# A change to a kernel

A Trainium2 kernel in raw Bass. Each change is traced through the code before it is run; then its result is given, and at the end why.

## The inputs

From the reference program:

~~~python
kernel_name = 'mk_adj_preln_d2_adj_256_6cda51'
~~~

The reference program's inputs, by name, type and shape:

~~~text
x: float32 [8, 2048, 256]
adj: int32 [2048, 2048]
L0_gnn_Wq: float32 [256, 256]
L0_gnn_bq: float32 [256]
L0_gnn_Wk: float32 [256, 256]
L0_gnn_bk: float32 [256]
L0_gnn_Wv: float32 [256, 256]
L0_gnn_bv: float32 [256]
L0_gnn_Wo: float32 [256, 256]
L0_gnn_bo: float32 [256]
L0_gnn_gamma: float32 [256]
L0_gnn_beta: float32 [256]
L1_gnn_W: float32 [256, 256]
L1_gnn_a: float32 [512, 1]
~~~

## The kernel

This version passes the check below. Parts that the changes do not touch are left out, as marked.

~~~python
from contextlib import ExitStack
import concourse.bass as bass
from concourse import mybir
F32 = mybir.dt.float32
F16 = mybir.dt.float16
BF16 = mybir.dt.bfloat16
U8 = mybir.dt.uint8
I32 = mybir.dt.int32
ALU = mybir.AluOpType
ACT = mybir.ActivationFunctionType
AX_X = mybir.AxisListType.X
RMAX = bass.bass_isa.ReduceOp.max
P = 128
EPS = 1e-5
CLIP = 10.0
EXP_HI = 22026.465794806718
EXP_LO = 4.5399929762484854e-05
SLOPE = 0.2
R_CAP = 100.0
CREDIT = 16
def gnn_two_layers(nc, x, adj_t, wq_t, bq, wk_t, bk, wv_t, bv, wo_t, bo, gamma, beta, w1, a1, out):
    B, N, F = x.shape
    G = 512
    T = G // P
    NG = N // G
    NB = N // P
    KB = F // P
    DH = 64
    HEADS = F // DH
    PAIRS = HEADS // 2
    CHUNK = 256
    CH = N // CHUNK
    CB = CHUNK // P
    SLOTS = CH * PAIRS
    UNITS = 2 * SLOTS
    HALF = SLOTS // 2
    CHH = CH // 2
    PROJ = 6
    W1C = F + 2
    TURNS = 7
    HC = F + 1
    kq_d = nc.dram_tensor("kq_scratch", (B + 1, 4, F, N), F16, kind="Internal").ap()
    x1_d = nc.dram_tensor("x1_scratch", (B, N, F), F32, kind="Internal").ap()
    s1_d = nc.dram_tensor("s1_scratch", (B, NB, P), F32, kind="Internal").ap()
    inv_d = nc.dram_tensor("inv_scratch", (B, NG, 2, P, HEADS * CHH * G // P), F32, kind="Internal").ap()
    def rows(t, b, g):
        return t[b, bass.ds(g * G, G), :].rearrange("(t p) f -> p t f", p=P)
    with ExitStack() as ctx:
        def sb(name, shape, dt):
            return ctx.enter_context(nc.sbuf_tensor(name, shape, dt))
        def pb(name, shape):
            return ctx.enter_context(nc.psum_tensor(name, shape, F32))
        def sem(name):
            return ctx.enter_context(nc.semaphore(name))
        mask = sb("mask", [P, NB, N], U8)
        no_nb = sb("no_nb", [P, N], BF16)
        wqkv = [sb(f"w_{n}", [P, 2, KB, F], F16) for n in "qkv"]
        w1s = sb("w1s", [P, 2, KB, W1C], F16)
        wo = sb("wo", [P, KB, F], F32)
        bias_qk = sb("bias_qk", [P, 2, KB], F32)
        bv_b = sb("bv_b", [P, F], F32)
        bo_b = sb("bo_b", [P, F], F32)
        gamma_b = sb("gamma_b", [P, F], F32)
        beta_b = sb("beta_b", [P, F], F32)
        ident = sb("ident", [P, P], F32)
        pick = sb("pick", [P, 32 + CHH], F32)
        ones_bf = sb("ones_bf", [P, P], BF16)
        minus_half = sb("minus_half", [P, T], F32)
        exp_lo = sb("exp_lo", [P, 1], F32)
        ks = sb("ks", [P, HEADS, N], F16)
        v = sb("v", [P, NB, F], F32)
        h2 = sb("h2", [P, NB, HC], F32)
        nums = sb("nums", [P, SLOTS, G], F32)
        xg = [nums[:, 2 * i:2 * i + 2, :].rearrange("p a (t f) -> p (a t) f", f=F) for i in range(2)]
        hg = nums[:, 4:6, :].rearrange("p a (t f) -> p (a t) f", f=F)
        ln = [sb(f"ln{i}", [P, 11 * T], F32) for i in range(2)]
        kept = sb("kept", [P, NG, 2 * T], F32)
        limits = sb("limits", [P, 3, CB, G], F32)
        limit = [limits[:, i, :, :] for i in range(3)]
        lim_h = limits[:, :, :, :].rearrange("p i c n -> p i (c n)")
        ht = [t.rearrange("p a n -> p (a n)").bitcast(F16).rearrange("p (s n) -> p s n", s=2)
              for t in (lim_h[:, 0:1, :], nums[:, 6:8, :])]
        qs = sb("qs", [P, 2, HEADS, G], F16)
        probs = sb("probs", [P, 4, CB * G], F32)
        kq_s = [t.rearrange("p a n -> p (a n)").bitcast(F16).rearrange("p (i k n) -> p i k n", i=4, k=KB)
                for t in (lim_h[:, 1:3, :], probs[:, 0:2, :], lim_h[:, 1:3, :], nums[:, 12:16, :])]
        presum = sb("presum", [P, 4, G], F32)
        den_s = sb("den_s", [P, G], F32)
        den_r = sb("den_r", [P, HEADS * CHH * G // P], F32)
        inv_b = sb("inv_b", [P, PAIRS, CHH, G], F32)
        acc = sb("acc", [P, PAIRS, G], F32)
        ctx_t = sb("ctx_t", [P, PAIRS, G], F32)
        tg = sb("tg", [P, T, F], F32)
        xbg = sb("xbg", [P, T, F], F32)
        x1g = sb("x1g", [P, T, F], F32)
        h1t = sb("h1t", [P, 2, KB, G], F16)
        s12 = sb("s12", [P, 2, NB], F32)
        lt = sb("lt", [P, 11 * T], F32)
        kept_t = sb("kept_t", [P, 2 * T], F32)
        mx = sb("mx", [P, 2], F32)
        s1t = sb("s1t", [NB, P], F32)
        s2m = sb("s2m", [P, NB], F32)
        b12 = sb("b12", [P, 2, NB], F32)
        hs, hs_r = (x1g[:, :, :].rearrange("p t f -> p (t f)")[:, i * HC:(i + 1) * HC] for i in range(2))
        hs3 = sb("hs3", [P, 3, HC], BF16)
        x1t = inv_b[:, 0, 0:2, :].rearrange("p a (t f) -> p (a t) f", f=F)
        og = inv_b[:, 0, 2:4, :].rearrange("p a (t f) -> p (a t) f", f=F)
        rden = sb("rden", [P, T], F32)
        rvec = probs[:, 2:4, :].rearrange("p a n -> p (a n)")
        prob1 = probs[:, 0:2, :].rearrange("p a (c n) -> p (a c) n", c=CB)
        scaled = presum
        ps_s = [pb(f"ps_s{i}", [P, CB * G]) for i in range(2)]
        ps_n = [pb(f"ps_n{i}", [P, G]) for i in range(2)]
        ps_d = pb("ps_d", [P, G])
        ps_x = pb("ps_x", [P, G])
        kq_ps = [ps_n[0][:, :], ps_n[1][:, :], ps_s[1][:, 0:G], ps_s[1][:, G:2 * G]]
        acc1 = [ps_s[t // 2][:, G * (t % 2):G * (t % 2) + HC] for t in range(T)]
        const_in = sem("const_in")
        wst_in = [sem(f"wst_in{i}") for i in range(2)]
        wst_used = sem("wst_used")
        adj_in = [sem(f"adj_in{i}") for i in range(2)]
        adj_used = sem("adj_used")
        pool_set = sem("pool_set")
        mask_bf_ready = sem("mask_bf_ready")
        count_done = sem("count_done")
        setup_done = sem("setup_done")
        step = sem("step")
        x_in = [sem(f"x_in{i}") for i in range(2)]
        var_a = sem("var_a")
        inv_a = sem("inv_a")
        stats_a = sem("stats_a")
        h_ready = sem("h_ready")
        h_turned = sem("h_turned")
        ht_hi = sem("ht_hi")
        ht_ready = sem("ht_ready")
        proj_ready = sem("proj_ready")
        kq_hi = sem("kq_hi")
        kq_ready = sem("kq_ready")
        kq_out = [sem(f"kq_out{i}") for i in range(2)]
        v_ready = sem("v_ready")
        ks_in = sem("ks_in")
        q_in = [sem(f"q_in{i}") for i in range(PAIRS)]
        limit_ready = sem("limit_ready")
        scores_ready = sem("scores_ready")
# ... lines 145 to 147 left out
        num_ready = sem("num_ready")
        den_sum = sem("den_sum")
        num_taken = sem("num_taken")
        den_taken = sem("den_taken")
        den_in = sem("den_in")
        inv_ready = sem("inv_ready")
        inv_out = sem("inv_out")
        inv_in = [sem(f"inv_in{i}") for i in range(PAIRS)]
        divided = sem("divided")
        normed = sem("normed")
        tail_in = sem("tail_in")
        kept_ready = sem("kept_ready")
        tail_h = sem("tail_h")
        residual_ready = sem("residual_ready")
        tail_mm = sem("tail_mm")
        tail_taken = sem("tail_taken")
        var_t = sem("var_t")
        inv_t = sem("inv_t")
        centred = sem("centred")
        x1_ready = sem("x1_ready")
        x1_out = sem("x1_out")
        var_u = sem("var_u")
        inv_u = sem("inv_u")
        stats_u = sem("stats_u")
        h1_ready = sem("h1_ready")
        h1t_hi = sem("h1t_hi")
        s1_turned = sem("s1_turned")
# ... lines 175 to 192 left out
        counted = [
            chain_a, chain_t, chain_u, chain_d, chain_s, *x_in, var_a, inv_a, stats_a, h_ready,
            h_turned, ht_hi, ht_ready, proj_ready, kq_hi, kq_ready, *kq_out, v_ready, ks_in, *q_in, limit_ready,
            scores_ready, exp_ready, probs_ready, presum_ready, num_ready, num_taken, den_sum, den_taken, den_in, inv_ready, inv_out, *inv_in,
            divided, normed, tail_in, kept_ready, tail_h, residual_ready, tail_mm, tail_taken, var_t, inv_t, centred, x1_ready, x1_out, var_u, inv_u,
            stats_u, h1_ready, h1t_hi, s1_turned, s1_taken, s1_out, s2_max, s2_all, s2m_ready, b12_ready, *s1_in, s1_cap, r_ready,
            hs_ready, scaled_ready, prob1_ready, prob1_used, agg_ready, x1_in, out_ready, out_done,
        ]
        block = ctx.enter_context(nc.Block())
        BETWEEN = [
# ... lines 203 to 210 left out
        PROJECT = [x for x in BETWEEN if x[0] in ("stats", "shift", "norm", "turn", "high", "low", "make", "take")]
        LATE = [(w, n) for n in range(sum(w == "make" for w, _ in BETWEEN), NG * PROJ) for w in ("make", "take")]
        R_PARTS = ((0, G), (G, N))
        def halfs_slots(half):
            return [HALF * half + PAIRS * c + p for p in range(PAIRS) for c in range(CHH)]
        DIVIDE_FIRST = dict(zip(range(11, SLOTS), (halfs_slots(0)[i:j] for i, j in ((0, 1), (1, 3), (3, 5), (5, 7), (7, 8)))))
        DIVIDE_SECOND = dict(zip(range(3, 7), (halfs_slots(1)[i:i + 2] for i in range(0, HALF, 2))))
        def hold(eng):
            eng.nop(nofuse=True)
        wst = [xg[0][:, 0:KB, :], xg[1][:, 0:KB, :]]
        a1_b = [hg[:, i, :] for i in range(2)]
        adj_st = [probs[:, 2 * i:2 * i + 2, :].rearrange("p a n -> p (a n)").bitcast(I32) for i in range(2)]
        mask_bf = [presum[:, 2 * i:2 * i + 2, :].rearrange("p a n -> p (a n)").bitcast(BF16) for i in range(2)]
        @block.sync
        def _(sp):
            for s in counted:
                sp.sem_inc(s, CREDIT)
            def load_const(dst, src):
                sp.dma_start(dst, src).then_inc(const_in, 16)
            load_const(wo[:, :, :], wo_t.rearrange("(k p) o -> p k o", p=P))
            for i, t in enumerate((bq, bk)):
                with nc.allow_non_contiguous_dma(reason="one small column per partition"):
                    load_const(bias_qk[:, i, :], t.rearrange("(k p) -> p k", p=P))
            for dst, t in ((bv_b, bv), (bo_b, bo), (gamma_b, gamma), (beta_b, beta)):
                load_const(dst[:, :], t.rearrange("(a f) -> a f", a=1).to_broadcast([P, F]))
            for i in range(2):
                load_const(a1_b[i], a1[i:i + 1, :].to_broadcast([P, F]))
            for i, w in enumerate((wq_t, wk_t, wv_t, w1)):
                if i >= 2:
                    sp.wait_ge(wst_used, i - 1)
                sp.dma_start(wst[i % 2], w.rearrange("(k p) o -> p k o", p=P)).then_inc(wst_in[i % 2], 16)
            for c in range(NB):
                if c >= 2:
                    sp.wait_ge(adj_used, c - 1)
                sp.dma_start(adj_st[c % 2], adj_t[c * P:(c + 1) * P, :]).then_inc(adj_in[c % 2], 16)
            sp.wait_ge(setup_done, 1)
            def load_x(b, g, gi):
                if g >= 2:
                    sp.wait_ge(h_ready, gi - 1 + CREDIT)
                sp.dma_start(xg[g % 2], rows(x, b, g)).then_inc(x_in[g % 2], 16)
            def store_projected(b, g, gi):
                sp.wait_ge(kq_ready, 4 * gi + 4 + CREDIT)
                sp.dma_start(kq_d[b, :, :, bass.ds(g * G, G)].rearrange("i (k p) n -> p (i k) n", p=P),
                             kq_s[g][:, :, :, :].rearrange("p i k n -> p (i k) n")).then_inc(kq_out[min(g, 1)], 16)
            def load_q(b, g, pair):
                for half in range(2):
                    for h in (2 * pair, 2 * pair + 1):
                        sp.dma_start(qs[half * DH:(half + 1) * DH, :, h, :],
                                     kq_d[b, 2:4, h * DH:(h + 1) * DH, bass.ds(g * G, G)]
                                     .rearrange("i d n -> d i n")).then_inc(q_in[pair], 16)
            def load_tail(b, g, gi):
                sp.wait_ge(x1_ready, gi + CREDIT)
                sp.dma_start(xbg[:, :, :], rows(x, b, g)).then_inc(tail_in, 16)
            def store_x1(b, g, gi):
                sp.wait_ge(x1_ready, gi + 1 + CREDIT)
                sp.dma_start(rows(x1_d, b, g), x1g[:, :, :]).then_inc(x1_out, 16)
            def spread(b, g, gi, half):
                hg_i = 2 * gi + half
                sp.wait_ge(den_taken, hg_i + 1 + CREDIT)
                hold(sp)
                sp.wait_ge(inv_ready, hg_i + CREDIT)
                hold(sp)
                sp.wait_ge(inv_out, 16 * hg_i + CREDIT)
                rows_h = P // HEADS
                for h in range(HEADS):
                    sp.dma_start(den_r[rows_h * h:rows_h * (h + 1), :], den_s[32 * h:32 * h + CHH, :]
                                 .rearrange("c (i n) -> c i n", i=rows_h // CHH)).then_inc(den_in, 16)
                sp.wait_ge(inv_ready, hg_i + 1 + CREDIT)
                sp.dma_start(inv_d[b, g, half, :, :], den_r[:, :]).then_inc(inv_out, 16)
                sp.wait_ge(normed, SLOTS * gi + HALF * half + CREDIT)
                hold(sp)
                sp.wait_ge(inv_out, 16 * (hg_i + 1) + CREDIT)
                for h in range(HEADS):
                    sp.dma_start(inv_b[h % 2 * DH:(h % 2 + 1) * DH, h // 2, :, :],
                                 inv_d[b, g, half, rows_h * h:rows_h * (h + 1), :]
                                 .rearrange("r n -> (r n)").rearrange("(a c n) -> a c n", a=1, c=CHH)
                                 .to_broadcast([DH, CHH, G])).then_inc(inv_in[h // 2], 16)
            def store_out(b, g, gi):
                sp.wait_ge(out_ready, 4 * gi + 4 + CREDIT)
                sp.dma_start(rows(out, b, g), og[:, :, :]).then_inc(out_done, 16)
            def finish_projection(b, n, g0):
                store_projected(b, NG - 1, g0 + NG - 1)
                sp.wait_ge(kq_out[0], 16 * n + CREDIT)
                hold(sp)
                sp.wait_ge(kq_out[1], 16 * (NG - 1) * n + CREDIT)
                hold(sp)
                for part in range(2):
                    sp.dma_start(ks[part * DH:(part + 1) * DH, :, :],
                                 kq_d[b, part, :, :].rearrange("(h d) n -> d h n", d=DH)).then_inc(ks_in, 16)
                for pair in range(PAIRS):
                    load_q(b, 0, pair)
            load_x(0, 0, 0)
# ... lines 303 to 309 left out
            with sp.Fori(0, B) as b:
                sp.wait_ge(out_done, 16 * NG * b + CREDIT)
                hold(sp)
                spread(b, 0, NG * b, 0)
                with sp.Fori(1, NG) as g:
                    gi = NG * b + g
                    for pair in range(PAIRS):
                        sp.wait_ge(scores_ready, UNITS * gi - 2 * (PAIRS - 1 - pair) + CREDIT)
                        load_q(b, g, pair)
                    load_tail(b, g - 1, gi - 1)
# ... lines 320 to 326 left out
                sp.wait_ge(normed, SLOTS * gl + HALF + CREDIT)
                hold(sp)
                load_x(nb, 0, g0)
                load_x(nb, 1, g0 + 1)
# ... lines 331 to 339 left out
                sp.wait_ge(s1_out, 16 * (b + 1) + CREDIT)
                sp.wait_ge(x1_out, 16 * (NG * b + NG) + CREDIT)
                hold(sp)
                for i, (at, to) in enumerate(R_PARTS):
                    sp.dma_start(rvec[:, at:to], s1_d[b, at // P:to // P, :].rearrange("m p -> (m p)")
# ... lines 345 to 352 left out
        def work_views(work):
            return (work[:, 0:6 * T].rearrange("p (t s) -> p t s", t=T), work[:, 6 * T:8 * T].rearrange("p (t s) -> p t s", t=T),
                    work[:, 8 * T:9 * T], work[:, 9 * T:10 * T], work[:, 10 * T:11 * T])
        def variances(dve, src, work, done, chain, n):
            st, mv, var, _, _ = work_views(work)
            for t in range(T):
                last = nc.vector.bn_stats(st[:, t, :], src[:, t, :])
            last.then_inc(chain, 1)
            dve.wait_ge(chain, n + 1 + CREDIT)
            hold(dve)
            for t in range(T):
                last = nc.vector.bn_aggr(mv[:, t, :], st[:, t:t + 1, :])
            last.then_inc(chain, 1)
            dve.wait_ge(chain, n + 2 + CREDIT)
            nc.vector.tensor_scalar(var, mv[:, :, 1], EPS, None, ALU.add).then_inc(done, 1)
        def inverse_deviations(work, inv, done):
            var = work_views(work)[2]
            nc.gpsimd.tensor_tensor(inv, var, minus_half[:, :], ALU.pow).then_inc(done, 1)
        def shifts(work, inv, shift, done):
            mv = work_views(work)[1]
            nc.vector.scalar_tensor_tensor(out=shift, in0=mv[:, :, 0], scalar=-1.0, in1=inv,
                                           op0=ALU.mult, op1=ALU.mult).then_inc(done, 1)
        def norm_args(inv, shift, t):
            return dict(scale=inv[:, t:t + 1], bias=shift[:, t:t + 1])
        @block.gpsimd
        def _(pool):
            nc.gpsimd.memset(ident[:, :], 0.0).then_inc(pool_set, 1)
            pool.wait_ge(pool_set, 1)
            nc.gpsimd.affine_select(out=ident[:, :], in_=ident[:, :], compare_op=ALU.not_equal, fill=1.0,
                                    base=0, pattern=[[-1, P]], channel_multiplier=1).then_inc(pool_set, 1)
            nc.gpsimd.memset(minus_half[:, :], -0.5)
            nc.gpsimd.memset(h2[:, :, F:HC], 1.0).then_inc(pool_set, 1)
            pool.wait_ge(const_in, 16 * 9)
            pool.wait_ge(setup_done, 1)
            def deviations_a(gi, g):
                pool.wait_ge(var_a, gi + 1 + CREDIT)
                pool.wait_ge(pool_set, 3)
                pool.wait_ge(kept_ready, gi - NG + 1 + CREDIT)
                inverse_deviations(ln[g % 2], kept[:, g, 0:T], inv_a)
            def tail_step(gi, s):
                if s == RESIDUAL:
                    pool.wait_ge(tail_h, gi + 1 + CREDIT)
                    for t in range(T):
                        nc.gpsimd.tensor_tensor(tg[:, t, :], tg[:, t, :], bo_b[:, :], ALU.add)
                    for t in range(T):
                        last = nc.gpsimd.tensor_tensor(xbg[:, t, :], xbg[:, t, :], beta_b[:, :], ALU.add)
                    last.then_inc(residual_ready, 1)
                if s == VAR_T:
                    pool.wait_ge(var_t, gi + 1 + CREDIT)
                    inverse_deviations(lt, work_views(lt)[3], inv_t)
                if s == VAR_U:
                    pool.wait_ge(var_u, gi + 1 + CREDIT)
                    inverse_deviations(lt, work_views(lt)[3], inv_u)
            RESIDUAL, VAR_T, VAR_U = 5, 9, 11
            def attend(gi, g, tail):
                for s in range(SLOTS):
                    if tail:
                        tail_step(gi - 1, s)
                    for u in (2 * s, 2 * s + 1):
                        pool.wait_ge(probs_ready, UNITS * gi + u + 1 + CREDIT)
                        pool.wait_ge(den_sum, CH * gi + s // PAIRS + CREDIT)
                        nc.gpsimd.tensor_tensor(presum[:, u % 4, :], probs[:, u % 4, 0:G],
                                                probs[:, u % 4, G:2 * G], ALU.add).then_inc(presum_ready, 1)
            for task, g in PROJECT:
                if task == "stats":
                    deviations_a(g, g)
            with pool.Fori(0, B) as b:
                attend(NG * b, 0, False)
                with pool.Fori(1, NG) as g:
                    attend(NG * b + g, g, True)
                for task, n in BETWEEN:
                    if task == "stats":
                        deviations_a(NG * b + NG + n, n)
                    if task in ("residual", "var", "var_u"):
                        tail_step(NG * b + NG - 1, dict(residual=RESIDUAL, var=VAR_T, var_u=VAR_U)[task])
                pool.wait_ge(s2_max, b + 1 + CREDIT)
                hold(pool)
                nc.gpsimd.partition_all_reduce(mx[:, 1:2], mx[:, 0:1], P, RMAX).then_inc(s2_all, 1)
        @block.vector
        def _(dve):
            steps = [0]
            def link(ins):
                steps[0] += 1
                ins.then_inc(step, 1)
                dve.wait_ge(step, steps[0])
            link(nc.vector.memset(pick[:, :], 0.0))
            link(nc.vector.memset(pick[:, CHH - 1::CHH], 1.0))
            nc.vector.memset(exp_lo[:, :], EXP_LO)
            link(nc.vector.memset(ones_bf[:, :], 1.0))
            dve.wait_ge(const_in, 16 * 9)
            for i in range(4):
                dve.wait_ge(wst_in[i % 2], 16 * (i // 2 + 1))
                if i < 3:
                    dst, src = wqkv[i], wst[i % 2]
                else:
                    ext = tg[:, 0:3, :].rearrange("p t f -> p (t f)")[:, 0:KB * W1C].rearrange("p (k c) -> p k c", k=KB)
                    prod = x1g[:, 0:2 * KB, :]
                    for k in range(KB):
                        nc.vector.tensor_copy(ext[:, k, 0:F], wst[1][:, k, :])
                        for j in range(2):
                            last = nc.vector.tensor_tensor(prod[:, 2 * k + j, :], wst[1][:, k, :], a1_b[j], ALU.mult)
                    link(last)
                    for k in range(KB):
                        last = nc.vector.tensor_reduce(ext[:, k, F:F + 2], prod[:, 2 * k:2 * k + 2, :], AX_X, ALU.add)
                    link(last)
# ... lines 458 to 477 left out
            def stats(gi, g, xi):
                dve.wait_ge(x_in[g % 2], 16 * xi + CREDIT)
                dve.wait_ge(inv_a, gi - 1 + CREDIT)
                dve.wait_ge(stats_a, gi - 1 + CREDIT)
                variances(dve, xg[g % 2], ln[g % 2], var_a, chain_a, 2 * gi)
            def shift(gi, g):
                dve.wait_ge(inv_a, gi + 1 + CREDIT)
                shifts(ln[g % 2], kept[:, g, 0:T], kept[:, g, T:2 * T], stats_a)
            def low(gi, g):
                dve.wait_ge(ht_hi, gi + 1 + CREDIT)
                nc.vector.tensor_tensor(ht[g % 2][:, 1, :], ps_s[0][:, :], ht[g % 2][:, 0, :], ALU.subtract)\
                    .then_inc(ht_ready, 1)
# ... lines 490 to 500 left out
                                                   bv_b[:, :], ALU.add)
                last.then_inc(v_ready, 1)
            def bound(gi, u):
                dve.wait_ge(exp_ready, UNITS * gi + u + 1 + CREDIT)
                if u % HEADS == 0:
                    dve.wait_ge(limit_ready, CH * gi + u // HEADS + 1 + CREDIT)
                dve.wait_ge(presum_ready, UNITS * gi + u - 3 + CREDIT)
                dve.wait_ge(num_ready, SLOTS * gi + u // 2 - 1 + CREDIT)
                nc.vector.scalar_tensor_tensor(
                    out=probs[:, u % 4, :], in0=ps_s[u % 2][:, :], scalar=EXP_LO,
                    in1=limit[u // HEADS % 3][:, :, :].rearrange("p c n -> p (c n)"),
                    op0=ALU.max, op1=ALU.min).then_inc(probs_ready, 1)
            def invert(gi, half):
                dve.wait_ge(den_in, 64 * (2 * gi + half + 1) + CREDIT)
                nc.vector.reciprocal(den_r[:, :], den_r[:, :]).then_inc(inv_ready, 1)
            def divide(gi, slots):
                for s in slots:
                    c, p = s // PAIRS, s % PAIRS
                    dve.wait_ge(inv_in[p], 32 * (2 * gi + c // CHH + 1) + CREDIT)
                    dve.wait_ge(num_taken, SLOTS * gi + s + 1 + CREDIT)
                    dst = acc[:, p, :] if c == 0 else nums[:, s, :]
                    nc.vector.tensor_tensor(dst, nums[:, s, :], inv_b[:, p, c % CHH, :], ALU.mult)\
                        .then_inc(divided, 1)
                for s in slots:
                    c, p = s // PAIRS, s % PAIRS
                    n = (halfs_slots(0) + halfs_slots(1)).index(s)
                    dve.wait_ge(divided, SLOTS * gi + n + 1 + CREDIT)
                    dve.wait_ge(normed, SLOTS * gi + n + CREDIT)
                    if c == 0:
                        dve.sem_inc(normed, 1)
                        continue
                    dst = ctx_t if c == CH - 1 else acc
                    nc.vector.tensor_tensor(dst[:, p, :], acc[:, p, :], nums[:, s, :], ALU.add).then_inc(normed, 1)
            def tail_add(gi, a):
                if a == 0:
                    dve.wait_ge(residual_ready, gi + 1 + CREDIT)
                dve.wait_ge(tail_mm, TURNS * gi + a + 1 + CREDIT)
                nc.vector.tensor_tensor(tg[:, 2 * a:2 * a + 2, :],
                                        ps_x[:, :].rearrange("p (t f) -> p t f", t=2),
                                        tg[:, 2 * a:2 * a + 2, :], ALU.add).then_inc(tail_taken, 1)
            def tail_var(gi):
                dve.wait_ge(tail_taken, TURNS * gi + 2 + CREDIT)
                variances(dve, tg, lt, var_t, chain_t, 2 * gi)
            def tail_x1(gi):
                dve.wait_ge(inv_t, gi + 1 + CREDIT)
                dve.wait_ge(x1_out, 16 * gi + CREDIT)
                _, mv, _, inv, _ = work_views(lt)
                for t in range(T):
                    last = nc.vector.scalar_tensor_tensor(out=tg[:, t, :], in0=tg[:, t, :], scalar=mv[:, t, 0:1],
                                                          in1=gamma_b[:, :], op0=ALU.subtract, op1=ALU.mult)
                last.then_inc(centred, 1)
                dve.wait_ge(centred, gi + 1 + CREDIT)
                for t in range(T):
                    last = nc.vector.scalar_tensor_tensor(out=x1g[:, t, :], in0=tg[:, t, :], scalar=inv[:, t:t + 1],
                                                          in1=xbg[:, t, :], op0=ALU.mult, op1=ALU.add)
                last.then_inc(x1_ready, 1)
            def tail_var_u(gi):
                dve.wait_ge(x1_ready, gi + 1 + CREDIT)
                variances(dve, x1g, lt, var_u, chain_u, 2 * gi)
            def tail_shift(gi):
                dve.wait_ge(inv_u, gi + 1 + CREDIT)
                shifts(lt, *work_views(lt)[3:5], stats_u)
            def tail_low(gi, k):
                dve.wait_ge(h1t_hi, KB * gi + k + 1 + CREDIT)
                nc.vector.tensor_tensor(h1t[:, 1, k, :], ps_x[:, :], h1t[:, 0, k, :], ALU.subtract)\
                    .then_inc(tail_taken, 1)
            def attend(gi, start, prev, more):
                if start:
                    bound(gi, 0)
                    bound(gi, 1)
                for s in range(SLOTS):
                    if prev:
                        finish_early(gi - 1, s)
                    if s + 1 < SLOTS:
                        bound(gi, 2 * s + 2)
                        bound(gi, 2 * s + 3)
                    elif more:
                        bound(gi + 1, 0)
# ... lines 579 to 584 left out
            def finish_early(gi, s):
                if s == 8:
                    tail_add(gi, 1)
                if s in (13, 14):
                    tail_low(gi, s - 13)
# ... lines 590 to 603 left out
            def aggregate(gi, mb):
                dve.wait_ge(scaled_ready, NB * gi + mb + 1 + CREDIT)
                if mb == 3:
                    dve.wait_ge(agg_ready, T * gi + CREDIT)
                else:
                    dve.wait_ge(prob1_used, (NB - 1) * gi + (mb - 2 if mb < 3 else mb - 3) + CREDIT)
                nc.vector.scalar_tensor_tensor(
                    out=prob1[:, mb % 4, :], in0=scaled[:, mb % 4, :], scalar=b12[:, 1, mb:mb + 1],
                    in1=mask[:, mb, bass.ds(self_g[0] * G, G)], op0=ALU.max, op1=ALU.mult).then_inc(prob1_ready, 1)
            self_g = [0]
            def emit(gi):
                dve.wait_ge(x1_in, 16 * (gi + 1) + CREDIT)
                dve.wait_ge(out_done, 16 * gi + CREDIT)
                for t in range(T):
                    dve.wait_ge(agg_ready, T * gi + t + 1 + CREDIT)
                    dve.wait_ge(out_ready, T * gi + t + CREDIT)
                    nc.vector.reciprocal(rden[:, t:t + 1], acc1[t][:, F:HC]).then_inc(chain_d, 1)
                    dve.wait_ge(chain_d, T * gi + t + 1 + CREDIT)
                    nc.vector.scalar_tensor_tensor(out=og[:, t, :], in0=acc1[t][:, 0:F], scalar=rden[:, t:t + 1],
                                                   in1=x1t[:, t, :], op0=ALU.mult, op1=ALU.add).then_inc(out_ready, 1)
            S_LINKS = 5
            def task_a(g0, b, task, n):
                if task == "stats":
                    stats(g0 + n, n, NG // 2 * b + n // 2 + 1)
                if task == "shift":
                    shift(g0 + n, n)
                if task == "low":
                    low(g0 + n, n)
                if task == "take":
                    project(g0 + n // PROJ, n // PROJ, n % PROJ)
            for task, n in PROJECT + LATE:
                task_a(0, 0, task, n)
            with dve.Fori(0, B) as b:
# ... lines 637 to 641 left out
                for task, n in BETWEEN:
# ... lines 643 to 657 left out
                    if task == "low_h":
                        tail_low(gl, n)
                dve.wait_ge(tail_taken, TURNS * (gl + 1) + CREDIT)
                nc.vector.tensor_reduce(mx[:, 0:1], s12[:, 1, :], AX_X, ALU.max).then_inc(s2_max, 1)
                dve.wait_ge(s1_turned, b + 1 + CREDIT)
# ... lines 663 to 673 left out
                def link_b(ins):
                    n[0] += 1
                    ins.then_inc(chain_s, 1)
                    dve.wait_ge(chain_s, S_LINKS * b + n[0] + CREDIT)
                def sum_features():
                    dve.wait_ge(x1_out, 16 * NG * (b + 1) + CREDIT)
                    link_b(nc.vector.tensor_reduce(hs[:, :], h2[:, :, :].rearrange("p m f -> p f m"), AX_X, ALU.add))
                    link_b(nc.vector.tensor_copy(hs3[:, 0, :], hs[:, :]))
                    link_b(nc.vector.tensor_tensor(hs_r[:, :], hs[:, :], hs3[:, 0, :], ALU.subtract))
                    link_b(nc.vector.tensor_copy(hs3[:, 1, :], hs_r[:, :]))
                    link_b(nc.vector.tensor_tensor(hs[:, :], hs_r[:, :], hs3[:, 1, :], ALU.subtract))
                    nc.vector.tensor_copy(hs3[:, 2, :], hs[:, :]).then_inc(hs_ready, 1)
# ... lines 686 to 699 left out
        def _(act):
            def norm(gi, g):
                act.wait_ge(stats_a, gi + 1 + CREDIT)
                act.wait_ge(h_turned, gi + CREDIT)
                for t in range(T):
                    last = nc.scalar.activation(hg[:, t, :], xg[g % 2][:, t, :], ACT.Relu, **norm_args(kept[:, g, 0:T], kept[:, g, T:2 * T], t))
                last.then_inc(h_ready, 1)
            def high(gi, g):
                act.wait_ge(h_turned, gi + 1 + CREDIT)
                act.wait_ge(proj_ready, PROJ * (gi - 1) + CREDIT)
                nc.scalar.copy(ht[g % 2][:, 0, :], ps_s[0][:, :]).then_inc(ht_hi, 1)
            def project(gi, g, i, n):
                if i >= 4:
                    return
                act.wait_ge(proj_ready, PROJ * gi + i + 1 + CREDIT)
                if g == 2 and i == 0:
                    act.wait_ge(kq_out[0], 16 * n + CREDIT)
                w, k = 1 - i // 2, i % 2
                nc.scalar.activation(kq_s[g][:, 2 * (i // 2), k, :], kq_ps[i], ACT.Identity,
                                     bias=bias_qk[:, w, k:k + 1]).then_inc(kq_hi, 1)
            def exp(gi, u):
                act.wait_ge(scores_ready, UNITS * gi + u + 1 + CREDIT)
                nc.scalar.activation(ps_s[u % 2][:, :], ps_s[u % 2][:, :], ACT.Exp, scale=DH ** -0.5).then_inc(exp_ready, 1)
            def take_num(gi, s):
                act.wait_ge(num_ready, SLOTS * gi + s + 1 + CREDIT)
                act.wait_ge(normed, SLOTS * gi - (HALF if s < HALF else 0) + CREDIT)
                nc.scalar.copy(nums[:, s, :], ps_n[s % 2][:, :]).then_inc(num_taken, 1)
            def take_den(gi, half):
                act.wait_ge(den_sum, CH * gi + CHH * (half + 1) + CREDIT)
                act.wait_ge(den_in, 64 * (2 * gi + half) + CREDIT)
                nc.scalar.copy(den_s[:, :], ps_d[:, :]).then_inc(den_taken, 1)
            def take_kept(gi, g):
                act.wait_ge(tail_h, gi + CREDIT)
                hold(act)
                nc.scalar.copy(kept_t[:, :].unsqueeze(1), kept[:, bass.ds(g, 1), :]).then_inc(kept_ready, 1)
            def renew_h(gi):
                act.wait_ge(tail_in, 16 * (gi + 1) + CREDIT)
                act.wait_ge(kept_ready, gi + 1 + CREDIT)
                act.wait_ge(tail_mm, TURNS * (gi - 1) + 4 + CREDIT)
                for t in range(T):
                    last = nc.scalar.activation(tg[:, t, :], xbg[:, t, :], ACT.Relu, **norm_args(kept_t[:, 0:T], kept_t[:, T:2 * T], t))
                last.then_inc(tail_h, 1)
            def rectify(gi):
                act.wait_ge(stats_u, gi + 1 + CREDIT)
                for t in range(T):
                    last = nc.scalar.activation(tg[:, t, :], x1g[:, t, :], ACT.Relu,
                                                **norm_args(*work_views(lt)[3:5], t))
                last.then_inc(h1_ready, 1)
            def tail_high(gi, k):
                act.wait_ge(tail_mm, TURNS * gi + 3 + k + CREDIT)
                nc.scalar.copy(h1t[:, 0, k, :], ps_x[:, :]).then_inc(h1t_hi, 1)
            def take_features(gi, g, a):
                act.wait_ge(tail_mm, TURNS * gi + 5 + a + CREDIT)
                hold(act)
                nc.scalar.copy(h2[:, bass.ds(T * g + 2 * a, 2), 0:F], ps_x[:, :].rearrange("p (t f) -> p t f", t=2))\
                    .then_inc(tail_taken, 1)
            def take_s(gi, g):
                act.wait_ge(tail_mm, TURNS * gi + 7 + CREDIT)
                hold(act)
                nc.scalar.copy(s12[:, :, bass.ds(T * g, T)], ps_x[:, 0:2 * T].rearrange("p (t c) -> p c t", c=2))\
                    .then_inc(tail_taken, 1)
            def tail_early(gi, g, s):
                if s == 15:
                    take_features(gi, g, 1)
            def tail_step(gi, g, s):
                if s == 3:
                    take_kept(gi, g)
                if s == 4:
                    renew_h(gi)
                if s == 11:
                    rectify(gi)
                if s in (12, 13):
                    tail_high(gi, s - 12)
                if s == 14:
                    take_features(gi, g, 0)
                if s == 15:
                    take_s(gi, g)
            def expand(gi, g, c):
                act.wait_ge(probs_ready, UNITS * gi + (HEADS * (c - 2) if c >= 3 else (-HEADS, 0, -2 * HEADS)[c]) + CREDIT)
                hold(act)
                nc.scalar.activation(limit[c % 3][:, :, :], mask[:, CB * c:CB * c + CB, bass.ds(g * G, G)],
                                     ACT.Identity, scale=EXP_HI - EXP_LO, bias=exp_lo[:, :]).then_inc(limit_ready, 1)
            def attend(gi, g, start, prev, more):
# ... lines 783 to 787 left out
                for s in range(SLOTS):
# ... lines 789 to 801 left out
                    c = s // 2 + 2
                    if s % 2 == 0 and c < CH:
                        expand(gi, g, c)
                    elif s % 2 == 0 and more:
                        expand(gi + 1, g + 1, c - CH)
                    if prev:
                        tail_step(gi - 1, g - 1, s)
            def scale(gi, g, mb):
                act.wait_ge(prob1_ready, NB * gi + max(mb - 3, 0) + CREDIT)
                hold(act)
                nc.scalar.activation(scaled[:, mb % 4, :], rvec[:, bass.ds(g * G, G)], ACT.Copy,
                                     scale=b12[:, 0, mb:mb + 1]).then_inc(scaled_ready, 1)
            def task_a(g0, b, task, n):
                if task == "norm":
                    norm(g0 + n, n)
                if task == "high":
                    high(g0 + n, n)
                if task == "take":
                    project(g0 + n // PROJ, n // PROJ, n % PROJ, b + 1)
# ... lines 821 to 823 left out
            with act.Fori(0, B) as b:
                act.wait_ge(kq_out[0], 16 * (b + 1) + CREDIT)
                act.wait_ge(kq_out[1], 16 * (NG - 1) * (b + 1) + CREDIT)
                hold(act)
                attend(NG * b, 0, True, False, True)
                with act.Fori(1, NG - 1) as g:
# ... lines 830 to 860 left out
        def _(pe):
            PARTS = ((0, 0), (0, 1), (1, 0))
# ... lines 863 to 872 left out
            def turn(gi, g):
                pe.wait_ge(h_ready, gi + 1 + CREDIT)
                pe.wait_ge(ht_ready, gi + CREDIT)
                if g == 0:
                    pe.wait_ge(probs_ready, UNITS * gi + CREDIT)
                for k in range(KB):
                    for t in range(T):
                        mm = nc.tensor.transpose(ps_s[0][:, k * G + t * P:k * G + (t + 1) * P],
                                                 hg[:, t, k * P:(k + 1) * P], ident[:, :])
                mm.then_inc(h_turned, 1)
            def project(gi, g, i):
# ... lines 884 to 888 left out
                if i < 4:
                    pe.wait_ge(kq_ready, 4 * gi + i - 3 + CREDIT)
                    w, fb = wqkv[1 - i // 2], i % 2
                    n = 0
                    for k in range(KB):
                        for a, c in PARTS:
                            mm = nc.tensor.matmul(kq_ps[i], w[:, a, k, fb * P:(fb + 1) * P], h[:, c, k * G:(k + 1) * G],
                                                  start=(n == 0), stop=(n == 3 * KB - 1))
                            n += 1
                    mm.then_inc(proj_ready, 1)
# ... lines 899 to 902 left out
                for t in range(2):
                    n = 0
                    for k in range(KB):
                        for a, c in PARTS:
                            at = k * G + (2 * (i - 4) + t) * P
                            mm = nc.tensor.matmul(ps_d[:, t * F:(t + 1) * F], h[:, a, at:at + P], wqkv[2][:, c, k, :],
                                                  start=(n == 0), stop=(n == 3 * KB - 1))
                            n += 1
                mm.then_inc(proj_ready, 1)
            def task_a(g0, task, n):
                if task == "turn":
                    turn(g0 + n, n)
                if task == "make":
                    project(g0 + n // PROJ, n // PROJ, n % PROJ)
            def score(gi, u):
                h, c = u % HEADS, u // HEADS
                if c == 0 and h % 2 == 0:
                    pe.wait_ge(q_in[h // 2], 64 * (gi + 1) + CREDIT)
                pe.wait_ge(probs_ready, UNITS * gi + u - 1 + CREDIT)
                for cb in range(CB):
                    for part in range(2):
                        mm = nc.tensor.matmul(ps_s[u % 2][:, cb * G:(cb + 1) * G],
                                              ks[:, h, (CB * c + cb) * P:(CB * c + cb + 1) * P],
                                              qs[:, part, h, :], start=(part == 0), stop=(part == 1))
                mm.then_inc(scores_ready, 1)
            def context(gi, s):
                c, p = s // PAIRS, s % PAIRS
                pe.wait_ge(probs_ready, UNITS * gi + 2 * s + 2 + CREDIT)
                pe.wait_ge(num_taken, SLOTS * gi + s - 1 + CREDIT)
                for cb in range(CB):
                    for h in range(2):
                        mm = nc.tensor.matmul(ps_n[s % 2][h * DH:(h + 1) * DH, :],
                                              v[:, CB * c + cb, (2 * p + h) * DH:(2 * p + h + 1) * DH],
                                              probs[:, (2 * s + h) % 4, cb * G:(cb + 1) * G],
                                              start=(cb == 0), stop=(cb == CB - 1))
                mm.then_inc(num_ready, 1)
            def denominator(gi, c):
                pe.wait_ge(presum_ready, UNITS * gi + HEADS * (c + 1) + CREDIT)
                if c % CHH == 0:
                    pe.wait_ge(den_taken, 2 * gi + c // CHH + CREDIT)
                for h in range(HEADS):
                    mm = nc.tensor.matmul(ps_d[32 * h:32 * (h + 1), :], pick[:, CHH - 1 - c % CHH:CHH + 31 - c % CHH],
                                          presum[:, h, :], start=(c % CHH == 0), stop=(c % CHH == CHH - 1),
                                          tile_position=(0, 32 * h))
                mm.then_inc(den_sum, 1)
            def tail_out(gi, a):
                if a == 0:
                    pe.wait_ge(normed, SLOTS * (gi + 1) + CREDIT)
                pe.wait_ge(tail_taken, TURNS * gi + a + CREDIT)
                for t in range(2):
                    for k in range(KB):
                        at = (2 * a + t) * P
                        mm = nc.tensor.matmul(ps_x[:, t * F:(t + 1) * F], ctx_t[:, k, at:at + P], wo[:, k, :],
                                              start=(k == 0), stop=(k == KB - 1))
                mm.then_inc(tail_mm, 1)
            def tail_turn(gi, k):
                if k == 0:
                    pe.wait_ge(h1_ready, gi + 1 + CREDIT)
                pe.wait_ge(tail_taken, TURNS * gi + 2 + k + CREDIT)
                for t in range(T):
                    mm = nc.tensor.transpose(ps_x[:, t * P:(t + 1) * P], tg[:, t, k * P:(k + 1) * P], ident[:, :])
                mm.then_inc(tail_mm, 1)
            def project_1(dst, t, columns):
                n = 0
                for k in range(KB):
                    for a, c in PARTS:
                        mm = nc.tensor.matmul(dst, h1t[:, a, k, t * P:(t + 1) * P], w1s[:, c, k, columns],
                                              start=(n == 0), stop=(n == 3 * KB - 1))
                        n += 1
                return mm
            def tail_features(gi, a):
                pe.wait_ge(tail_taken, TURNS * gi + 4 + a + CREDIT)
                for t in range(2):
                    mm = project_1(ps_x[:, t * F:(t + 1) * F], 2 * a + t, slice(0, F))
                mm.then_inc(tail_mm, 1)
            def tail_s(gi):
                pe.wait_ge(tail_taken, TURNS * gi + 6 + CREDIT)
                for t in range(T):
                    mm = project_1(ps_x[:, 2 * t:2 * t + 2], t, slice(F, W1C))
                mm.then_inc(tail_mm, 1)
            def tail_early(gi, s):
                if s == 7:
                    tail_out(gi, 0)
                if s == 15:
                    tail_features(gi, 1)
            def tail_step(gi, s):
                if s == 7:
                    tail_out(gi, 1)
                if s in (12, 13):
                    tail_turn(gi, s - 12)
                if s == 14:
                    tail_features(gi, 0)
                if s == 15:
                    tail_s(gi)
            def attend(gi, start, prev, more):
# ... lines 998 to 1000 left out
                for s in range(SLOTS):
# ... lines 1002 to 1007 left out
                    if s == 0 and prev:
                        denominator(gi - 1, CH - 1)
                    if s > 0 and s % PAIRS == 0:
                        denominator(gi, s // PAIRS - 1)
                    if prev:
                        tail_early(gi - 1, s)
# ... lines 1014 to 1033 left out
            with pe.Fori(0, B) as b:
# ... lines 1035 to 1042 left out
                attend(gl, False, True, False)
                denominator(gl, CH - 1)
                for task, n in BETWEEN:
                    task_a(gl + 1, task, n)
# ... lines 1047 to 1052 left out
                    if task == "s":
                        tail_s(gl)
                pe.wait_ge(tail_taken, TURNS * (gl + 1) + CREDIT)
                nc.tensor.transpose(ps_x[0:NB, 0:P], s12[:, 0, :], ident[:, :]).then_inc(s1_turned, 1)
                for task, n in LATE:
                    task_a(gl + 1, task, n)
                pe.wait_ge(kq_ready, 4 * (gl + 1 + NG) + CREDIT)
                hold(pe)
                with pe.Fori(0, NG) as g:
                    for mb in range(NB):
                        if mb == NB - 1:
                            pe.wait_ge(hs_ready, b + 1 + CREDIT)
                            hold(pe)
                        aggregate(NG * b + g, g, mb)
def kernel(**inputs):
# ... lines 1068 to 1070 left out
    def t(a):
        return np.ascontiguousarray(np.asarray(a).T)
    p = {k.replace("L0_gnn_", "").replace("L1_gnn_", "L1_"): np.asarray(v) for k, v in inputs.items()}
    B, N, F = p["x"].shape
# ... lines 1075 to 1082 left out
    for name, a in host.items():
        a = np.ascontiguousarray(a)
        arrays[f"in_{name}"] = a
        args.append(nc.dram_tensor(f"in_{name}", a.shape, mybir.dt.from_np(a.dtype), kind="ExternalInput").ap())
    args.append(nc.dram_tensor("out_x", (B, N, F), F32, kind="ExternalOutput").ap())
# ... lines 1088 to 1091 left out
~~~

## The check

Each version is built for the chip and then run in the instruction-level simulator with its race detector on. The run must end, and the outputs must be finite and agree with the reference within bounds. A version can fail by a data race, a semaphore race, a deadlock, NaN or inf, wrong values, a read of memory that it has not written, or a refusal by the build. The simulator fills memory that was never written with NaN and refuses most reads of bytes that still belong to an earlier tile. The race detector takes semaphore waits and drains, with what follows from them, as order. Queue order serves between TensorE's matmuls and transposes, except in the row-tile case below; on another engine it does not order a compute instruction's write after an earlier compute instruction's read, whatever the distance. It also counts as data races, when nothing orders them, two engines on one PSUM bank and 32-partition quadrant, reads included; two matmuls from different row tiles of one tiling mode into one bank and quadrant; and two Pool instructions in which different Q7 cores both read or both write the same 16 partitions, the cores being counted from each operand's start partition. A wait on an engine's compute instruction covers its earlier compute instructions. Most reads of SBUF or PSUM bytes last written under another tensor's name are refused, padding included.

## Change 1, to the kernel above

~~~diff
--- before.py
+++ after.py
@@ -84,7 +84,7 @@
         probs = sb("probs", [P, 4, CB * G], F32)
         kq_s = [t.rearrange("p a n -> p (a n)").bitcast(F16).rearrange("p (i k n) -> p i k n", i=4, k=KB)
                 for t in (lim_h[:, 1:3, :], probs[:, 0:2, :], lim_h[:, 1:3, :], nums[:, 12:16, :])]
-        presum = sb("presum", [P, 4, G], F32)
+        presum = sb("presum", [P, 2 * HEADS, G], F32)
         den_s = sb("den_s", [P, G], F32)
         den_r = sb("den_r", [P, HEADS * CHH * G // P], F32)
         inv_b = sb("inv_b", [P, PAIRS, CHH, G], F32)
@@ -92,8 +92,8 @@
         ctx_t = sb("ctx_t", [P, PAIRS, G], F32)
         tg = sb("tg", [P, T, F], F32)
         xbg = sb("xbg", [P, T, F], F32)
-        x1g = sb("x1g", [P, T, F], F32)
-        h1t = sb("h1t", [P, 2, KB, G], F16)
+        x1g = xbg
+        h1t = ctx_t[:, :, :].rearrange("p a n -> p (a n)").bitcast(F16).rearrange("p (a k n) -> p a k n", a=2, k=KB)
         s12 = sb("s12", [P, 2, NB], F32)
         lt = sb("lt", [P, 11 * T], F32)
         kept_t = sb("kept_t", [P, 2 * T], F32)
@@ -108,7 +108,7 @@
         rden = sb("rden", [P, T], F32)
         rvec = probs[:, 2:4, :].rearrange("p a n -> p (a n)")
         prob1 = probs[:, 0:2, :].rearrange("p a (c n) -> p (a c) n", c=CB)
-        scaled = presum
+        scaled = presum[:, 0:4, :]
         ps_s = [pb(f"ps_s{i}", [P, CB * G]) for i in range(2)]
         ps_n = [pb(f"ps_n{i}", [P, G]) for i in range(2)]
         ps_d = pb("ps_d", [P, G])
@@ -259,7 +259,9 @@
                                      kq_d[b, 2:4, h * DH:(h + 1) * DH, bass.ds(g * G, G)]
                                      .rearrange("i d n -> d i n")).then_inc(q_in[pair], 16)
             def load_tail(b, g, gi):
-                sp.wait_ge(x1_ready, gi + CREDIT)
+                sp.wait_ge(x1_out, 16 * gi + CREDIT)
+                hold(sp)
+                sp.wait_ge(h1_ready, gi + CREDIT)
                 sp.dma_start(xbg[:, :, :], rows(x, b, g)).then_inc(tail_in, 16)
             def store_x1(b, g, gi):
                 sp.wait_ge(x1_ready, gi + 1 + CREDIT)
@@ -410,8 +412,8 @@
                         tail_step(gi - 1, s)
                     for u in (2 * s, 2 * s + 1):
                         pool.wait_ge(probs_ready, UNITS * gi + u + 1 + CREDIT)
-                        pool.wait_ge(den_sum, CH * gi + s // PAIRS + CREDIT)
-                        nc.gpsimd.tensor_tensor(presum[:, u % 4, :], probs[:, u % 4, 0:G],
+                        pool.wait_ge(den_sum, CH * gi + s // PAIRS - 1 + CREDIT)
+                        nc.gpsimd.tensor_tensor(presum[:, u % (2 * HEADS), :], probs[:, u % 4, 0:G],
                                                 probs[:, u % 4, G:2 * G], ALU.add).then_inc(presum_ready, 1)
             for task, g in PROJECT:
                 if task == "stats":
@@ -530,6 +532,8 @@
                         dve.sem_inc(normed, 1)
                         continue
                     dst = ctx_t if c == CH - 1 else acc
+                    if c == CH - 1:
+                        dve.wait_ge(tail_mm, TURNS * gi + CREDIT)
                     nc.vector.tensor_tensor(dst[:, p, :], acc[:, p, :], nums[:, s, :], ALU.add).then_inc(normed, 1)
             def tail_add(gi, a):
                 if a == 0:
@@ -543,7 +547,6 @@
                 variances(dve, tg, lt, var_t, chain_t, 2 * gi)
             def tail_x1(gi):
                 dve.wait_ge(inv_t, gi + 1 + CREDIT)
-                dve.wait_ge(x1_out, 16 * gi + CREDIT)
                 _, mv, _, inv, _ = work_views(lt)
                 for t in range(T):
                     last = nc.vector.scalar_tensor_tensor(out=tg[:, t, :], in0=tg[:, t, :], scalar=mv[:, t, 0:1],
@@ -942,7 +945,7 @@
                     pe.wait_ge(den_taken, 2 * gi + c // CHH + CREDIT)
                 for h in range(HEADS):
                     mm = nc.tensor.matmul(ps_d[32 * h:32 * (h + 1), :], pick[:, CHH - 1 - c % CHH:CHH + 31 - c % CHH],
-                                          presum[:, h, :], start=(c % CHH == 0), stop=(c % CHH == CHH - 1),
+                                          presum[:, c % 2 * HEADS + h, :], start=(c % CHH == 0), stop=(c % CHH == CHH - 1),
                                           tile_position=(0, 32 * h))
                 mm.then_inc(den_sum, 1)
             def tail_out(gi, a):
~~~

### Trace

1. The hunks in order.
- `presum` grows from `[P, 4, G]` to `[P, 2 * HEADS, G]`. F = W1C - 2, and `x1t` packs two G-rows as T×F, so F = 256, HEADS = 4, and presum has 8 slots, 8 KiB more per partition.
- `x1g = xbg` merges two 4 KiB buffers. `h1t` becomes an F16 view of `ctx_t`: PAIRS·G·4 = 4096 B against 2·2·512·2 = 4096 B.
- `scaled` is the first four presum slots.
- `load_tail` now waits on `x1_out` 16·gi and `h1_ready` gi instead of `x1_ready` gi.
- The Pool presum wait on `den_sum` loosens by one, and the slot is u % 8.
- `divide` gains a `tail_mm` wait at TURNS·gi before writing ctx_t.
- `tail_x1` drops its `x1_out` wait.
- `denominator` reads slot c % 2 · 4 + h.

2. Space: +8 KiB for presum, −4 KiB for x1g, −4 KiB for h1t. The net is 0, so capacity is unchanged. The view of ctx_t has the same rearrange-and-bitcast form as `ht`, with a·k·n = 2·2·512 = 2048 halves.

3. Setup users of the merged names. `prod = x1g[:, 0:2 * KB, :]` uses 4 rows of xbg during setup; `mask_bf` slices presum `2 * i:2 * i + 2` for i = 0, 1, so slots 0..3, 4 KiB each as BF16 [2048], still legal. `prod` is over before `setup_done`, and `sp.wait_ge(setup_done, 1)` stands ahead of every load_tail. `hs, hs_r` slice x1g flat at 0:257 and 257:514, which lie in xbg.

4. Pool and presum slots. For u = 0..3 of chunk c the slots are 4(c%2)+h, since u = 4c + h. Before the change Pool waited den_sum CH·gi + c, meaning all earlier chunks were consumed. Now it waits for CH·gi + c − 1, meaning chunk c−2 is consumed, which is the last user of that slot group. CH = N/256; R_PARTS and NB ≥ 8 suggest N = 2048 (mask_bf covers 2048 BF16, adj_st 2048 I32), so CH = 8, SLOTS = 16, UNITS = 32. 32 % 8 = 0, so parity carries across groups: gi, c = 0 uses slots 0..3, last read by chunk CH−2 = 6 of gi−1; its wait is 8gi − 1 counts, covering chunks 0..6. Good. Chunk 1 at gi waits 8gi, so the last chunk 7 of gi−1 is done. The first trip waits CREDIT − 1, met at once by the increments of 16.

5. Does loosening affect probs? Pool reads probs slot u % 4; `bound` waits `presum_ready` u−3 before overwriting. Unchanged.
`denominator(gi, c)` waits `presum_ready` UNITS·gi + 4(c+1), covers its own 4 slots. Pool instructions are 128 partitions, each core on its own 16. No two cores share partitions.

6. presum against other users: `scaled` uses slots 0..3 after attend ends. ScalarE `scale` writes scaled of batch b. Previously the last denominator read slots 0..3; now chunk 7 reads 4..7 and chunk 6 reads 0..3. Scale's earliest write needs rvec, hence s1, hence tail work after the last denominator. PE issues `denominator(gl, CH - 1)` before the turn steps whose semaphores feed s1, and the skill's PSUM page has MATMULs completing in program order. So order holds.
In reverse, at batch b+1 Pool writes slots 0..3 in chunk 0 with wait 8gi−1 and `probs_ready`. The DVE reads of scaled (aggregate) precede bound on DVE; probs_ready is incremented by later DVE compute instructions, and a wait on an engine's compute instruction covers its earlier compute instructions. Closed. ScalarE's writes were read by DVE after `scaled_ready`. Closed.

7. xbg as x1g in the tail, group gi. Order: load_tail writes xbg; renew_h (ACT, `tail_in`) reads it; RESIDUAL on Pool adds beta in place after `tail_h`; tail_x1 on DVE: `out=x1g[:, t, :] ... in1=xbg[:, t, :]` same address, element by element. In-place on two-input scalar_tensor_tensor, exact overlap. Pool to DVE order: tail_add a == 0 waits `residual_ready`. Closed.
Then readers of x1g: variances (DVE), rectify (ACT, h1_ready), store_x1 (DMA, x1_out). The next writer is load_tail(gi+1), which waits x1_out 16(gi+1) and h1_ready gi+1. bn_stats of tail_var_u precede var_u, inv_u, stats_u, hence rectify, hence h1_ready. All covered. Does the removed wait in tail_x1 lose anything? tail_x1(gi) follows tail_in(gi) through renew_h, itself behind x1_out 16gi. Closed.

8. Is load_tail then deadlock-prone? SP order in the g loop: load_q pairs at the end of the scores of gi−1, then load_tail(b, g−1, gi−1), which waits x1_out 16(gi−1) and h1_ready gi−1. These belong to group gi−2's tail, which runs during attend(gi−1): rectify at ACT s = 11, tail_x1 somewhere earlier. store_x1 for gi−2 sits in the loop at a left-out place (lines 320 to 326 or before). The load_q wait needs scores UNITS·gi, the end of attend(gi−1), so rectify of gi−2 at step 11 is already past or imminent. store_x1(gi−2) must have been issued in the prior trip; previously tail_x1(gi−1) needed that same count too. The order inside the trip is load_tail, spread, presumably store_x1(g−1). Then x1_out 16(gi−1) was issued one trip earlier. No cycle seen.
For gi = first group of batch b>0, the x1_out total 16·gi is in step with one store per group; `sp.wait_ge(x1_out, 16 * (NG * b + NG) + CREDIT)` confirms it.

9. Semaphore race on h1_ready: after SP's opening CREDIT only ACT increments it. The x1_out wait 16·gi: could a later store contribute? store_x1(gi) comes after load_tail(gi), and one queue issues them. Closed. At store_x1, SP does not wait for the prior x1_out, but x1_ready(gi+1) follows tail_in(gi), which followed the wait on x1_out 16gi. Fine.

10. hs, hs_r in xbg: `sum_features` waits `x1_out` 16·NG·(b+1), so the last store is done; ACT's rectify of the last group precedes through tail_taken, which DVE waited. Does the next batch's load_tail write xbg while hs is in use? load_tail(b+1, 0) waits x1_out 16·NG(b+1) and h1_ready, which do not mention hs; but SP stands at load_q in the g = 1 trip on `scores_ready` of batch b+1, behind bound on DVE, after sum_features. Closed.

11. h1t over ctx_t. Writers of ctx_t: divide for c = CH−1, `normed`. Readers: tail_out(gi, 0/1), PE. Then tail_high (ACT) writes h1t[:, 0, k] after tail_mm TURNS·gi+3+k, i.e. after tail_turn, which is after both tail_outs in PE order. Closed for the write over ctx_t. tail_low (DVE) waits h1t_hi, likewise. Readers of h1t: tail_low on DVE, then on PE tail_features 0, 1 and tail_s, tail_mm counts 5, 6, 7 of TURNS = 7.

12. Next writer: divide in group gi+1's index. When do divisions of group gi run? DIVIDE_FIRST at s = 11..15 of attend(gi) for half 0, DIVIDE_SECOND at s = 3..6 of attend(gi+1) for half 1, which holds c = 7. Then tail_out(gi, 0) at early s = 7. The new wait is tail_mm TURNS·gi: all 7 turns of groups 0..gi−1. Tail gi−1 runs in attend(gi) with tail_features 1 at early s = 15 and tail_s at s = 15.

13. Is that early 15 for the same group? PE `tail_early(gi - 1, s)` and tail_step(gi − 1, s) both act in attend(gi) for group gi−1. At s = 15 early features 1 and then step s: but tail_features(a = 0) at step 14, then early 15. Hence tail gi−1 finishes within attend(gi). Divide c = 7 for gi at attend(gi+1), s = 5 or 6. Does PE need something behind DVE's wait? PE tail_s(gi−1) waits tail_taken 7(gi−1)+6, from ACT take_features at s = 15 in attend(gi), long before. No cycle. For the batch's last group, BETWEEN places the second divides and then the tail from tail_out on; the previous tail ended in attend. For the first group of the next batch, all TURNS were awaited. Index 7·gi for gi = 0 is CREDIT. Closed.

14. Does the tail_mm wait order PE reads against the DVE write? tail_s is the seventh increment and PE completes in order, so features 0 and 1 are covered. ACT/DVE writes into h1t precede those matmuls: tail_features waits tail_taken 7gi+4, where the counts are 2 from tail_add and 2 from tail_low. tail_low follows h1t_hi. Closed.

15. The first read of ctx_t in each group comes from real writes by both pairs: divide writes ctx_t[:, p, :] for p = 0, 1, full G. "Bytes under another tensor's name": h1t is a view of ctx_t, so the name is ctx_t. x1g is literally xbg.

16. DMA and tail_h: renew_h also reads xbg; Pool residual waits tail_h. Does Pool residual write xbg while anything of the prior group reads it? load_tail already ordered those. Is DVE's tail_x1 write ordered after ACT's renew_h read? tail_h to Pool to residual_ready to DVE. Closed.

17. The last group: load_tail in the left-out lines 320 to 326 must come after store_x1 of the group before; the same SP order must hold, since x1_out 16·gl must be met. If there load_tail(gl) preceded store_x1(gl−1), SP would hang. The g loop's unseen tail decides; the store of gi−1 inside trip g is natural, because x1_ready(gi−1) arises in attend(gi). But if store_x1 trailed by one trip, the old wait `x1_ready, gi` would stand while the new one would block. The deciding lines are partly left out; the old tail_x1 also needed x1_out 16·gi, yet in a DVE that could run after SP passed load_tail.

18. Weighing: every printed path closes. The riskiest access is divide's ctx_t write over h1t, closed by `dve.wait_ge(tail_mm, TURNS * gi + CREDIT)`; the remaining risk is the unseen position of store_x1 against load_tail. The forecast is a pass.

Verdict before the run: it passes the check (chance of passing: 77 in 100).

### Result

The version passed the check.

## Why change 1 passed

A near version failed with a data race:

~~~text
RaceCondition: Single-core race (core 0)
WRITE(xbg) without proper synchronization with prior op READ(xbg) which is DVE instruction #429, but this WRITE is only synchronized with DVE instructions through #426. The current op is SDMA packets on HWDGE queue of SP (qSPDynamicHW) engines 0,1,2,3,4,5,6,7,8,9,10,11,12,13,14,15 (#140 on engine 0).
Prior Instruction I-2607 : DVE BNStats wait:S[x1_ready]>=R[DVE_tmp_2513] out=[dt.float32@lt_set:[[44, 128], [1, 6]]] in=[dt.float32@xbg_set:[[1024, 128], [1, 256]]] 
[cut]
~~~

From that version to this one:

~~~diff
--- before.py
+++ after.py
@@ -261,4 +261,6 @@
             def load_tail(b, g, gi):
                 sp.wait_ge(x1_out, 16 * gi + CREDIT)
+                hold(sp)
+                sp.wait_ge(h1_ready, gi + CREDIT)
                 sp.dma_start(xbg[:, :, :], rows(x, b, g)).then_inc(tail_in, 16)
             def store_x1(b, g, gi):
~~~

The place most likely to break was the shared buffer `x1g = xbg`. The next group's `load_tail` now overwrites the bytes that `store_x1`, `variances(dve, x1g, lt, var_u, chain_u, 2 * gi)` and `rectify` read. Two waits guard it. `sp.wait_ge(x1_out, 16 * gi + CREDIT)` covers the store's read. `sp.wait_ge(h1_ready, gi + CREDIT)` covers both engines' reads: ACT's `rectify` increments `h1_ready` after `stats_u`, which comes through `inv_u` and `var_u` from the DVE statistics.

The near version differs only by lacking `hold(sp)` and that `h1_ready` wait. Its message names WRITE(xbg) by SP's DMA against READ(xbg) by a DVE BNStats that waited on `x1_ready`, which is `tail_var_u`. The load was synchronized with DVE only through #426, while the read is #429: a completed store proves that `x1_ready` was reached, but not that the later statistics ended.

The rule, from the check's text and the message, is that a write needs order, from semaphore waits or drains and what follows from them, after every earlier reader on another engine or queue. The `rectify` read would likely be exposed too; the message does not name it.

Of the other changes, `divide`'s write of `ctx_t` over `h1t` is ordered by `dve.wait_ge(tail_mm, TURNS * gi + CREDIT)`, and Pool's reuse of the `presum` slots by the `den_sum` wait with two slot groups.

On a chip. No chip run of this version is shown, and a pass in the simulator leaves that open.

The trace in hindsight. The forecast was right. Step 7 decided it: it traced bn_stats to `var_u`, `inv_u`, `stats_u`, `rectify` and `h1_ready`, the very chain that the near version's load did not wait on. Step 2's "The net is 0" is right: `presum` grows from 4 to 2·4 slots of 2048 B, +8192 B, while `x1g` and `h1t` free 4096 B each; recounted, that is 0. Step 3's "4 KiB each as BF16 [2048]" is right too: 2·512·4 = 4096 B. Step 13 is false in "s = 5 or 6": `halfs_slots(1)` is 8, 10, 12, 14, 9, 11, 13, 15, so `DIVIDE_SECOND` places slots 14 and 15, those with c = 7, at s = 4 and s = 6. Its conclusion stands, since tail gi−1 has finished within attend(gi).

Steps 8 and 17 rested on left-out lines for the position of `store_x1`; step 8's "presumably store_x1(g−1)" was a guess. The pass settles that the new `x1_out` wait does not hang there. Steps 6 and 13 also leaned on partly left-out scheduling.

To carry over. When two buffers become one, list every reader of the old contents on each engine and queue, and check that the next DMA write waits on a semaphore that follows each one; a store's completion does not cover compute reads issued beside it.
